# A change to a kernel

A Trainium2 kernel in Tile for eight cores. Each change is traced through the code before it is run; then its result is given, and at the end why.

## The inputs

From the reference program:

~~~python
kernel_name = 'mk_seq_postln_d1_jaxref_r8_73e5c8'
~~~

The reference program's inputs, by name, type and shape, before any split over the cores:

~~~text
L0_attn_x: bfloat16 [2, 1024, 256]
L0_attn_w_dkv: bfloat16 [256, 64]
L0_attn_w_kr: bfloat16 [256, 64]
L0_attn_w_uk: bfloat16 [64, 2048]
L0_attn_w_uv: bfloat16 [64, 2048]
L0_attn_w_dq: bfloat16 [256, 192]
L0_attn_w_qr: bfloat16 [192, 1024]
L0_attn_w_uq: bfloat16 [192, 2048]
L0_attn_w_o: bfloat16 [2048, 256]
L0_ffn_w1: bfloat16 [682, 256]
L0_ffn_w3: bfloat16 [682, 256]
L0_ffn_w2: bfloat16 [256, 682]
~~~

## The kernel

This version passes the check below. Lines that stand in the diff are not repeated here, as marked.

~~~python
import numpy as np
import ml_dtypes
from contextlib import ExitStack
import concourse.bass as bass
import concourse.tile as tile
from concourse import mybir
BF = mybir.dt.bfloat16
HF = mybir.dt.float16
F32 = mybir.dt.float32
ACT = mybir.ActivationFunctionType
ALU = mybir.AluOpType
AX = mybir.AxisListType
S = 1024
D = 256
TOK = 256
HID = 682
HS = 86
# ... lines 18 to 23 stand in the diff
        "L0_attn_x": ("core_a", None, None),
        "L0_attn_w_uq": (None, ALL8),
        "L0_attn_w_uk": (None, ALL8),
        "L0_attn_w_uv": (None, ALL8),
        "L0_attn_w_o": (ALL8, None),
        "L0_ffn_w2": (ALL8, None),
    }
def _tables():
    inv = 1.0 / 10000.0 ** (np.arange(0, 64, 2, dtype=np.float32) / 64.0)
    ang = np.arange(S, dtype=np.float32)[:, None] * inv[None, :].astype(np.float32)
    cc = np.repeat(np.cos(ang).T, 2, axis=0)
    ss = np.repeat(np.sin(ang).T, 2, axis=0)
    ss[0::2] *= -1.0
    full = np.stack([np.concatenate([cc, cc]), np.concatenate([ss, ss])], axis=1)
    keys = np.concatenate([full[0:64, :, 0:512], full[64:128, :, 512:1024]], axis=0)
    return np.ascontiguousarray(full).astype(np.float16), np.ascontiguousarray(keys).astype(np.float16)
def kernel(tc: tile.TileContext, ins: dict, outs: list) -> None:
    nc = tc.nc
    x = ins["L0_attn_x"]
    g = lambda n: ins["L0_attn_" + n]
    f = lambda n: ins["L0_ffn_" + n]
    out = outs[0]
    groups = [list(range(8))]
    full_np, keys_np = _tables()
    table = nc.inline_tensor(full_np, name="rope_tab")
    ktable = nc.inline_tensor(keys_np, name="rope_keys")
    eye_h = nc.inline_tensor(np.eye(128, dtype=np.float16), name="eye_h")
    eye_b = nc.inline_tensor(np.eye(128, dtype=ml_dtypes.bfloat16), name="eye_b")
    mk = np.ones((8, 128), np.float32)
    mk[7, 0:6] = 0.0
    mask_t = nc.inline_tensor(mk, name="mask_t")
# ... lines 55 to 63 stand in the diff
        eyeh = cp.tile([128, 128], HF, name="eyeh")
# ... lines 65 to 103 stand in the diff
        for i, n in enumerate(("w1", "w3")):
            nc.sync.dma_start(out=w13[:, i, :], in_=f(n)[bass.ds(hoff, HS), :])
# ... lines 106 to 136 stand in the diff
        def swap(dst, src, eng):
            d = dst.rearrange("p (i two) -> p i two", two=2)
            v = src.rearrange("p (i two) -> p i two", two=2)
            for b in range(2):
                eng.tensor_copy(d[:, :, b], v[:, :, 1 - b])
        wks = cp.tile([128, 2, 64], BF, name="wks")
# ... lines 143 to 236 stand in the diff
        part_all = cp.tile([128, 8, 3], F32, name="part_all")
# ... lines 238 to 297 stand in the diff
            st = wp.tile([128, 6], F32, name="st")
# ... lines 299 to 377 stand in the diff
~~~

## The check

Each version is built for the chip and then run in the instruction-level simulator with its race detector on. The run must end, and the outputs must be finite and agree with the reference within bounds. A version can fail by a data race, a semaphore race, a deadlock, NaN or inf, wrong values, a read of memory that it has not written, or a refusal by the build. The simulator fills memory that was never written with NaN and refuses most reads of bytes that still belong to an earlier tile. Tile gives a tile its slot at its first write; tiles of one tag take their slots in the order in which the code first writes them, while other ready work may be reordered; a deadlock over slots is found when the kernel is built.

## Change 1, to the kernel above

~~~diff
--- before.py
+++ after.py
@@ -18,6 +18,9 @@
 SHIFT = 60.0
 SCALE = float(1.0 / np.sqrt(np.float32(192.0)))
 EPS = 1e-5
+R_LO = float(np.exp(-80.0))
+R_HI = float(np.exp(60.0))
+BIAS = -SHIFT
 ALL8 = ("core_a", "core_b", "hbm")
 def input_shard_spec():
     return {
@@ -55,9 +58,8 @@
     with ExitStack() as es:
         cp = es.enter_context(tc.sbuf_pool(name="const", bufs=1))
         wp = es.enter_context(tc.sbuf_pool(name="work", bufs=2))
-        ppool = es.enter_context(tc.sbuf_pool(name="pt", bufs=4))
+        ppool = es.enter_context(tc.sbuf_pool(name="pt", bufs=5))
         psS = es.enter_context(tc.psum_pool(name="psS", bufs=2))
-        psA = es.enter_context(tc.psum_pool(name="psA", bufs=1))
         psB = es.enter_context(tc.psum_pool(name="psB", bufs=1))
         xb = [cp.tile([128, 4, 256], BF, name=f"xb{i}") for i in range(2)]
         eyeb = cp.tile([128, 128], BF, name="eyeb")
@@ -65,39 +67,34 @@
         wuqs = cp.tile([128, 2, 256], BF, name="wuqs")
         wuks = cp.tile([64, 256], BF, name="wuks")
         wk = cp.tile([128, 2, 192], BF, name="wk")
-        wdq = cp.tile([128, 2, 256], BF, name="wdq")
+        wdq = cp.tile([128, 2, 192], BF, name="wdq")
         kt = cp.tile([128, 2, 512], HF, name="kt")
         qt = cp.tile([128, 2, TOK], HF, name="qt")
         wqr = cp.tile([128, 1024], BF, name="wqr")
-        wqr2 = cp.tile([128, 1024], BF, name="wqr2")
-        wqr2r = cp.tile([128, 1024], BF, name="wqr2r")
+        wqr2 = cp.tile([64, 1024], BF, name="wqr2")
         wqrs = cp.tile([128, 1024], BF, name="wqrs")
+        wqr2s = cp.tile([64, 1024], BF, name="wqr2s")
         wuvs = cp.tile([64, 256], BF, name="wuvs")
         wos = cp.tile([128, 2, 256], BF, name="wos")
         w13 = cp.tile([HS, 2, 256], BF, name="w13")
         w2s = cp.tile([32, 688], BF, name="w2s")
         xo = cp.tile([128, 2, 256], BF, name="xo")
         mask = cp.tile([128, 1], F32, name="mask")
-        nc.sync.dma_start(out=xb[0][:], in_=x[0, 0:512].rearrange("(t p) d -> p t d", p=128))
-        nc.sync.dma_start(out=xb[1][:], in_=x[0, 512:1024].rearrange("(t p) d -> p t d", p=128))
-        nc.scalar.dma_start(out=eyeb[:], in_=eye_b[:, :])
-        nc.scalar.dma_start(out=wuqs[:, 0, :], in_=g("w_uq")[0:128, :])
-        nc.scalar.dma_start(out=wuqs[0:64, 1, :], in_=g("w_uq")[128:192, :])
-        nc.scalar.dma_start(out=wuqs[64:128, 1, :], in_=g("w_uq")[128:192, :])
-        nc.scalar.dma_start(out=wuks[:], in_=g("w_uk")[:, :])
+        nc.sync.dma_start(out=eyeb[:], in_=eye_b[:, :])
+        nc.scalar.dma_start(out=xb[0][:], in_=x[0, 0:512].rearrange("(t p) d -> p t d", p=128))
+        nc.sync.dma_start(out=wuqs[:, 0, :], in_=g("w_uq")[0:128, :])
+        nc.sync.dma_start(out=wuqs[0:64, 1, :], in_=g("w_uq")[128:192, :])
+        nc.sync.dma_start(out=wuks[:], in_=g("w_uk")[:, :])
+        nc.scalar.dma_start(out=xb[1][:], in_=x[0, 512:1024].rearrange("(t p) d -> p t d", p=128))
+        nc.scalar.dma_start(out=wdq[:], in_=g("w_dq").rearrange("(c p) n -> p c n", p=128))
+        nc.scalar.dma_start(out=wqr[:], in_=g("w_qr")[0:128, :])
         nc.sync.dma_start(out=wk[:, :, 0:64], in_=g("w_kr").rearrange("(c p) n -> p c n", p=128))
         nc.sync.dma_start(out=wk[:, :, 64:128], in_=g("w_dkv").rearrange("(c p) n -> p c n", p=128))
-        nc.scalar.dma_start(out=wdq[:, :, 0:192], in_=g("w_dq").rearrange("(c p) n -> p c n", p=128))
-        nc.sync.dma_start(out=wqr[:], in_=g("w_qr")[0:128, :])
         nc.sync.dma_start(out=kt[:], in_=ktable[:, :, :])
-        nc.sync.dma_start(out=wqr2[0:64, :], in_=g("w_qr")[128:192, :])
-        nc.sync.dma_start(out=wqr2r[64:128, :], in_=g("w_qr")[128:192, :])
         pid = nc.sync.partition_id()
         off = (pid % 4) * TOK
+        nc.sync.dma_start(out=wqr2[:], in_=g("w_qr")[128:192, :])
         nc.sync.dma_start(out=qt[:], in_=table[:, :, bass.ds(off, TOK)])
-        nc.sync.dma_start(out=eyeh[:], in_=eye_h[:, :])
-        nc.sync.dma_start(out=wuvs[:], in_=g("w_uv")[:, :])
-        nc.sync.dma_start(out=wos[:], in_=g("w_o").rearrange("(h p) n -> p h n", p=128))
         hoff = nc.s_assert_within(pid * HS - (pid // 7) * 6, 0, HID - HS,
                                   skip_runtime_bounds_check_because="pid <= 7, and pid // 7 takes the last slice back to HID - HS")
         nc.gpsimd.memset(w2s[:, 602:608], 0.0)
@@ -106,31 +103,50 @@
         nc.sync.dma_start(out=w2s[:, 0:602], in_=f("w2")[:, 0:602])
         nc.sync.dma_start(out=w2s[:, 608:688], in_=f("w2")[:, 602:682])
         nc.sync.dma_start(out=mask[:], in_=mask_t[bass.ds(pid, 1), :].rearrange("a p -> p a"))
+        nc.sync.dma_start(out=wuvs[:], in_=g("w_uv")[:, :])
+        nc.sync.dma_start(out=wos[:], in_=g("w_o").rearrange("(h p) n -> p h n", p=128))
+        nc.sync.dma_start(out=eyeh[:], in_=eye_h[:, :])
         nc.sync.dma_start(out=xo[:], in_=x[0, bass.ds(off, TOK), :].rearrange("(t p) d -> p t d", p=128))
         mhalf = cp.tile([128, 1], F32, name="mhalf")
         nc.gpsimd.memset(mhalf[:], -0.5)
         ones = cp.tile([128, 128], F32, name="ones")
         nc.gpsimd.memset(ones[:], 1.0)
-        nshift = cp.tile([128, 1], F32, name="nshift")
-        nc.gpsimd.memset(nshift[:], -SHIFT)
+        warm = cp.tile([128, 1], F32, name="warm")
+        nc.scalar.activation(warm[:], mhalf[:], ACT.Exp)
         pid_pe = nc.tensor.partition_id()
         off_pe = (pid_pe % 4) * TOK
+        es.enter_context(tc.manual_schedule(engines={mybir.EngineType.PE}))
+        def s_tile(dt=F32):
+            return psS.tile([128, 2, 512], dt, name="ps_s")
+        def bank(tag, shape, dt=F32):
+            return psB.tile(shape, dt, name="ps_" + tag)
         wqk_all = cp.tile([128, 8, 256], HF, name="wqk_all")
         wvo_all = cp.tile([128, 8, 256], HF, name="wvo_all")
         wqk_own = cp.tile([128, 256], HF, name="wqk_own")
-        tT = cp.tile([128, 640], BF, name="tT")
-        p = psA.tile([128, 640], BF, name="ps_a")
+        tT = cp.tile([128, 512], BF, name="tT")
+        xT = cp.tile([128, 2, S], BF, name="xT")
+        def x_t(n):
+            p = s_tile(BF)
+            for c in range(2):
+                for t in range(4):
+                    nc.tensor.transpose(p[:, c, t * 128:(t + 1) * 128], xb[n][:, t, c * 128:(c + 1) * 128], eyeb[:])
+            nc.vector.tensor_copy(xT[:, 0, n * 512:(n + 1) * 512], p[:, 0, :])
+            nc.scalar.copy(xT[:, 1, n * 512:(n + 1) * 512], p[:, 1, :])
+        p = bank("L", [128, 512], BF)
         for h in range(2):
-            for r in range(2):
-                nc.tensor.transpose(p[:, (h * 2 + r) * 128:(h * 2 + r + 1) * 128], wuqs[:, r, h * 128:(h + 1) * 128], eyeb[:])
-            nc.tensor.transpose(p[:, 512 + h * 64:576 + h * 64], wuks[:, h * 128:(h + 1) * 128], eyeb[0:64, 0:64])
+            nc.tensor.transpose(p[:, h * 192:h * 192 + 128], wuqs[:, 0, h * 128:(h + 1) * 128], eyeb[:])
+            nc.tensor.transpose(p[:, h * 192 + 128:h * 192 + 192], wuqs[0:64, 1, h * 128:(h + 1) * 128], eyeb[0:64, 0:64])
+            nc.tensor.transpose(p[:, 384 + h * 64:448 + h * 64], wuks[:, h * 128:(h + 1) * 128], eyeb[0:64, 0:64])
         nc.vector.tensor_copy(tT[:], p[:])
-        p = psB.tile([128, 2, 128], F32, name="ps_l")
-        for r in range(2):
-            for h in range(2):
-                nc.tensor.matmul(p[:, r, (1 - h) * 64:(2 - h) * 64], tT[:, (h * 2 + r) * 128:(h * 2 + r + 1) * 128],
-                                 tT[:, 512 + h * 64:576 + h * 64], start=True, stop=True)
-        nc.vector.tensor_copy(wqk_own[:], p[:].rearrange("p r n -> p (r n)"))
+        x_t(0)
+        p = bank("L", [128, 2, 128])
+        for h in range(2):
+            nc.tensor.matmul(p[:, 0, (1 - h) * 64:(2 - h) * 64], tT[:, h * 192:h * 192 + 128], tT[:, 384 + h * 64:448 + h * 64], start=True, stop=True)
+        for h in range(2):
+            nc.tensor.matmul(p[0:64, 1, (1 - h) * 64:(2 - h) * 64], tT[:, h * 192 + 128:h * 192 + 192], tT[:, 384 + h * 64:448 + h * 64], start=True, stop=True)
+        nc.gpsimd.memset(wqk_own[64:128, 128:256], 0.0)
+        nc.vector.tensor_copy(wqk_own[:, 0:128], p[:, 0, :])
+        nc.vector.tensor_copy(wqk_own[0:64, 128:256], p[0:64, 1, :])
         with tc.collective(replica_groups=groups, shared_outs=[wqk_all[:]], sems=1) as cc:
             inc = cc.remote_dma_broadcast_einops(wqk_all[:], wqk_own[:], remote_sem=cc.sems[0], repeat="R p f -> S p R f")
             cc.wait_inc(cc.sems[0], inc, acquire=[wqk_all[:]])
@@ -143,94 +159,114 @@
         for c in range(2):
             swap(wks[:, c, :], wk[:, c, 0:64], nc.gpsimd)
         nc.gpsimd.tensor_copy(wk[:, :, 128:192], wk[:, :, 64:128])
-        nc.gpsimd.tensor_copy(wdq[:, :, 192:256], wdq[:, :, 128:192])
         for hf in range(2):
             sl = slice(hf * 512, hf * 512 + 512)
             swap(wqrs[:, sl], wqr[:, sl], nc.gpsimd)
-            swap(wqr2[64:128, sl], wqr2r[64:128, sl], nc.gpsimd)
-        xT = cp.tile([128, 2, S], BF, name="xT")
-        for n in range(2):
-            p = psS.tile([128, 2, 512], BF, name="ps_s")
+            swap(wqr2s[:, sl], wqr2[:, sl], nc.gpsimd)
+        x_t(1)
+        cq = cp.tile([128, 2, TOK], HF, name="cq")
+        pc = bank("A", [128, 2, 256])
+        for m, mm in ((0, 128), (1, 64)):
             for c in range(2):
-                for t in range(4):
-                    nc.tensor.transpose(p[:, c, t * 128:(t + 1) * 128], xb[n][:, t, c * 128:(c + 1) * 128], eyeb[:])
-            nc.vector.tensor_copy(xT[:, 0, n * 512:(n + 1) * 512], p[:, 0, :])
-            nc.scalar.copy(xT[:, 1, n * 512:(n + 1) * 512], p[:, 1, :])
-        cq = cp.tile([128, 2, TOK], HF, name="cq")
-        pc = psA.tile([128, 2, 256], F32, name="ps_a")
-        for m in range(2):
-            for c in range(2):
-                nc.tensor.matmul(pc[:, m, :], wdq[:, c, m * 128:(m + 1) * 128], xT[:, c, bass.ds(off_pe, TOK)], start=c == 0, stop=c == 1)
-        nc.vector.tensor_copy(cq[:], pc[:])
+                nc.tensor.matmul(pc[0:mm, m, :], wdq[:, c, m * 128:m * 128 + mm], xT[:, c, bass.ds(off_pe, TOK)], start=c == 0, stop=c == 1)
+        nc.vector.tensor_copy(cq[:, 0, :], pc[:, 0, :])
+        nc.scalar.copy(cq[0:64, 1, :], pc[0:64, 1, :])
         kn = cp.tile([128, S], HF, name="kn")
         kf = cp.tile([128, S], HF, name="kf")
-        pk = psS.tile([128, 2, 512], F32, name="ps_s")
+        pk = s_tile()
         for i, wsrc in enumerate((wk, wks)):
             for c in range(2):
                 for n in range(2):
                     nc.tensor.matmul(pk[n * 64:n * 64 + 64, i, :], wsrc[:, c, 0:64], xT[:, c, n * 512:(n + 1) * 512], start=c == 0, stop=c == 1)
-        pl = psS.tile([128, 2, 512], F32, name="ps_s")
+        ta = wp.tile([128, 2, 512], HF, name="kta")
+        nc.vector.tensor_tensor(out=ta[:], in0=pk[:], in1=kt[:], op=ALU.mult)
+        pl = s_tile()
         for n in range(2):
             for c in range(2):
                 nc.tensor.matmul(pl[:, n, :], wk[:, c, 64:192], xT[:, c, n * 512:(n + 1) * 512], start=c == 0, stop=c == 1)
-        ta = wp.tile([128, 2, 512], HF, name="kta")
-        nc.vector.tensor_tensor(out=ta[:], in0=pk[:], in1=kt[:], op=ALU.mult)
         nc.scalar.copy(kn[64:128, :], pl[64:128].rearrange("p n k -> p (n k)"))
         nc.vector.tensor_tensor(out=kn[0:64, 0:512], in0=ta[0:64, 0], in1=ta[0:64, 1], op=ALU.add)
         nc.vector.tensor_tensor(out=kf[64:128, 512:1024], in0=ta[64:128, 0], in1=ta[64:128, 1], op=ALU.add)
+        nc.scalar.copy(kf[0:64, :], pl[0:64].rearrange("p n k -> p (n k)"))
         nc.vector.tensor_copy(kn[0:64, 512:1024], kf[64:128, 512:1024])
         nc.vector.tensor_copy(kf[64:128, 0:512], kn[0:64, 0:512])
-        nc.scalar.copy(kf[0:64, :], pl[0:64].rearrange("p n k -> p (n k)"))
         v1 = cp.tile([128, 8, 65], HF, name="v1")
         nc.gpsimd.memset(v1[:, :, 64:65], 1.0)
         def values():
-            pv = psB.tile([128, 8, 64], F32, name="ps_l")
+            pv = bank("O", [128, 8, 64])
             for t in range(8):
                 for c in range(2):
                     nc.tensor.matmul(pv[:, t, :], xT[:, c, t * 128:(t + 1) * 128], wk[:, c, 64:128], start=c == 0, stop=c == 1)
             nc.vector.tensor_copy(v1[:, :, 0:64], pv[:])
-        olat = cp.tile([128, 2, 16, 64], HF, name="olat")
-        lsum = cp.tile([128, 2, 16], F32, name="lsum")
-        qs = {}
-        def qprep(j):
-            ab = psA.tile([128, 2, 512], F32, name="ps_a")
+        qh = [cp.tile([128, 2, 2, 2, 128], HF, name=f"qh{m}") for m in range(4)]
+        def rope_q(j, early):
+            m, i = divmod(j, 2)
             sl = slice(j * 128, (j + 1) * 128)
-            nc.tensor.matmul(ab[:, 0, 0:256], wqr[:, sl], cq[:, 0, :], start=True, stop=False)
-            nc.tensor.matmul(ab[:, 1, 0:256], wqrs[:, sl], cq[:, 0, :], start=True, stop=False)
-            nc.tensor.matmul(ab[:, 0, 0:256], wqr2[0:64, sl], cq[0:64, 1, :], start=False, stop=True)
-            nc.tensor.matmul(ab[:, 1, 0:256], wqr2[64:128, sl], cq[64:128, 1, :], start=False, stop=True)
-            pq = psB.tile([128, 256], F32, name="ps_l")
+            if early:
+                ab = s_tile()[:, :, 0:256]
+            else:
+                ab = bank("A", [128, 2, 256])[:]
+            for k, (u, w) in enumerate(((wqr, wqr2), (wqrs, wqr2s))):
+                nc.tensor.matmul(ab[:, k, :], u[:, sl], cq[:, 0, :], start=True, stop=False)
+                nc.tensor.matmul(ab[:, k, :], w[:, sl], cq[0:64, 1, :], start=False, stop=True)
+            tq = wp.tile([128, 2, 256], HF, name="qta")
+            nc.vector.tensor_tensor(out=tq[:], in0=ab, in1=qt[:], op=ALU.mult)
+            for par in range(2):
+                r = slice(par * 64, par * 64 + 64)
+                t = tq[r].rearrange("p k (b q) -> p k b q", b=2)
+                eng = nc.vector if early else nc.gpsimd
+                eng.tensor_tensor(out=qh[m][r, :, par, i, :], in0=t[:, 0], in1=t[:, 1], op=ALU.add)
+        def lat_q(j):
+            m, i = divmod(j, 2)
+            pq = bank("L", [128, 2, 128])
             nc.tensor.matmul(pq[:], wqk_all[:, j, 0:128], cq[:, 0, :], start=True, stop=False)
             nc.tensor.matmul(pq[:], wqk_all[0:64, j, 128:256], cq[0:64, 1, :], start=False, stop=True)
-            tq = wp.tile([128, 2, 256], HF, name="qta")
-            nc.vector.tensor_tensor(out=tq[:], in0=ab[:, :, 0:256], in1=qt[:], op=ALU.mult)
-            q = cp.tile([128, 2, 256], HF, name=f"qh{j}")
-            nc.gpsimd.tensor_tensor(out=q[0:64, 0, :], in0=tq[0:64, 0, :], in1=tq[0:64, 1, :], op=ALU.add)
-            nc.gpsimd.tensor_tensor(out=q[64:128, 1, :], in0=tq[64:128, 0, :], in1=tq[64:128, 1, :], op=ALU.add)
-            nc.vector.tensor_copy(q[64:128, 0, :], pq[64:128, :])
-            nc.vector.tensor_copy(q[0:64, 1, :], pq[0:64, :])
-            qs[j] = q
-        pts = {}
-        def scores(h, b):
-            q = qs[h // 2]
-            k = kn if h % 2 == 0 else kf
-            pt = ppool.tile([128, 8, 128], BF, name="ptile")
-            ps = psS.tile([128, 8, 128], F32, name="ps_s")
-            for kb in range(8):
-                nc.tensor.matmul(ps[:, kb, :], k[:, kb * 128:(kb + 1) * 128], q[:, h % 2, b * 128:(b + 1) * 128], start=True, stop=True)
-            nc.scalar.activation(pt[:], ps[:], ACT.Exp, bias=nshift[:], scale=SCALE)
-            pts[h] = pt
-        def pvmm(j, b):
-            po = psB.tile([128, 2, 65], F32, name="ps_o")
+            nc.vector.tensor_copy(qh[m][64:128, :, 0, i, :], pq[64:128])
+            nc.vector.tensor_copy(qh[m][0:64, :, 1, i, :], pq[0:64])
+        olat = [[cp.tile([128, 2, 2, 64], HF, name=f"olat{b}{m}") for m in range(4)] for b in range(2)]
+        rsum = cp.tile([128, 2, 4, 2, 2], F32, name="rsum")
+        pts, pos, accs, oTs = {}, {}, {}, {}
+        def chunk(i):
+            return i // 16, (i // 4) % 4, (i // 2) % 2, i % 2
+        def scores(i):
+            b, m, par, kh = chunk(i)
+            k = kf if par else kn
+            ps = psS.tile([128, 4, 256], F32, name="ps_s")
+            for kb in range(4):
+                kk = (kh * 4 + kb) * 128
+                nc.tensor.matmul(ps[:, kb, :], k[:, kk:kk + 128], qh[m][:, b, par, :, :].rearrange("p i q -> p (i q)"), start=True, stop=True)
+            pt = ppool.tile([128, 4, 2, 128], BF, name="ptile")
+            nc.scalar.activation(pt[:].rearrange("p k i q -> p k (i q)"), ps[:], ACT.Exp, bias=BIAS, scale=SCALE)
+            pts[i] = pt
+        def normalize(po, b, m, par):
+            l = rsum[:, b, m, par, :]
+            nc.vector.reciprocal(l, po[:, :, 64])
+            nc.vector.tensor_tensor(out=olat[b][m][:, :, par, :], in0=po[:, :, 0:64], in1=l.unsqueeze(2).to_broadcast([128, 2, 64]), op=ALU.mult)
+        def pv(i):
+            b, m, par, kh = chunk(i)
+            if kh == 0:
+                pos[0] = bank("O", [128, 2, 65])
+            po = pos[0]
+            pt = pts.pop(i)
+            for u in range(2):
+                for kb in range(4):
+                    nc.tensor.matmul(po[:, u, :], pt[:, kb, u, :], v1[:, kh * 4 + kb, :], start=kh == 0 and kb == 0 and u == 0, stop=kh == 1 and kb == 3 and u == 1)
+            if kh == 1:
+                normalize(po, b, m, par)
+        def o_t(b, m, tag):
+            p = bank(tag, [128, 2, 128], HF)
             for i in range(2):
-                pt = pts.pop(2 * j + i)
-                for kb in range(8):
-                    nc.tensor.matmul(po[:, i, :], pt[:, kb, :], v1[:, kb, :], start=kb == 0, stop=kb == 7)
-            nc.vector.tensor_copy(lsum[:, b, 2 * j:2 * j + 2], po[:, :, 64])
-            rc = wp.tile([128, 2], F32, name="rc")
-            nc.vector.reciprocal(rc[:], lsum[:, b, 2 * j:2 * j + 2])
-            nc.vector.tensor_tensor(out=olat[:, b, 2 * j:2 * j + 2, :], in0=po[:, :, 0:64],
-                                    in1=rc[:].unsqueeze(2).to_broadcast([128, 2, 64]), op=ALU.mult)
+                nc.tensor.transpose(p[:, i, :], olat[b][m][:, i].rearrange("p h l -> p (h l)"), eyeh[:])
+            oT = wp.tile([128, 2, 128], HF, name="oT")
+            nc.vector.tensor_copy(oT[:], p[:])
+            oTs[b, m] = oT
+        def proj(b, m):
+            if m == 0:
+                accs[b] = bank("C", [128, 256])
+                nc.tensor.matmul(accs[b][:], eyeb[:], xo[:, b, :], start=True, stop=False)
+            oT = oTs.pop((b, m))
+            for i in range(2):
+                nc.tensor.matmul(accs[b][:], oT[:, i, :], wvo_all[:, 2 * m + i, :], start=False, stop=m == 3 and i == 1)
         sc = cp.tile([128, 8], F32, name="sc")
         neg = cp.tile([128, 3], F32, name="neg")
         part = cp.tile([128, 3], F32, name="part")
@@ -238,60 +274,63 @@
         ffn_own = cp.tile([128, 536], BF, name="ffn_own")
         ffn_all = cp.tile([128, 8, 536], BF, name="ffn_all")
         w13T = cp.tile([128, 4, 688], BF, name="w13T")
-        def prep_wvo():
-            wuvT = cp.tile([128, 128], BF, name="wuvT")
-            p = psB.tile([128, 128], BF, name="ps_o")
+        wuvT = cp.tile([128, 128], BF, name="wuvT")
+        wvo_own = cp.tile([128, 256], HF, name="wvo_own")
+        q13 = cp.tile([HS, 2, 256], BF, name="q13")
+        q2 = cp.tile([32, 688], BF, name="q2")
+        def gather(dst, src):
+            with tc.collective(replica_groups=groups, shared_outs=[dst[:]], sems=1) as cc:
+                inc = cc.remote_dma_broadcast_einops(dst[:], src[:], remote_sem=cc.sems[0], repeat="R p f -> S p R f")
+                cc.wait_inc(cc.sems[0], inc, acquire=[dst[:]])
+        def abs_sums():
+            nc.gpsimd.memset(part[:], 0.0)
+            ab = wp.tile([128, 688], BF, name="abscr")
+            for i in range(2):
+                nc.scalar.activation(ab[0:HS, 0:256], w13[:, i, :], ACT.Abs, accum_out=part[0:HS, i:i + 1])
+            nc.scalar.activation(ab[0:32, :], w2s[:], ACT.Abs, accum_out=part[0:32, 2:3])
+            nc.vector.tensor_scalar(out=part[:, 0:2], in0=part[:, 0:2], scalar1=mask[:, 0:1], scalar2=None, op0=ALU.mult)
+            gather(part_all, part)
+        def wvo_a():
+            p = bank("L", [128, 128], BF)
             for h in range(2):
                 nc.tensor.transpose(p[:, h * 64:h * 64 + 64], wuvs[:, h * 128:(h + 1) * 128], eyeb[0:64, 0:64])
             nc.vector.tensor_copy(wuvT[:], p[:])
-            p = psB.tile([128, 256], F32, name="ps_o")
+        def wvo_b():
+            p = bank("L", [128, 256])
             for h in range(2):
                 nc.tensor.matmul(p[h * 64:h * 64 + 64, :], wuvT[:, h * 64:h * 64 + 64], wos[:, h, :], start=True, stop=True)
-            wvo_own = cp.tile([128, 256], HF, name="wvo_own")
             nc.vector.tensor_copy(wvo_own[:], p[:])
-            nc.gpsimd.memset(part[:], 0.0)
-            with nc.allow_low_precision(reason="fp32 sums"):
-                for i in range(2):
-                    nc.vector.tensor_reduce(part[0:HS, i:i + 1], w13[:, i, :], axis=AX.X, op=ALU.add, apply_absolute_value=True)
-                nc.vector.tensor_reduce(part[0:32, 2:3], w2s[:], axis=AX.X, op=ALU.add, apply_absolute_value=True)
-            nc.vector.tensor_scalar(out=part[:, 0:2], in0=part[:, 0:2], scalar1=mask[:, 0:1], scalar2=None, op0=ALU.mult)
-            with tc.collective(replica_groups=groups, shared_outs=[wvo_all[:], part_all[:]], sems=1) as cc:
-                inc = cc.remote_dma_broadcast_einops(wvo_all[:], wvo_own[:], remote_sem=cc.sems[0], repeat="R p f -> S p R f")
-                inc += cc.remote_dma_broadcast_einops(part_all[:], part[:], remote_sem=cc.sems[0], repeat="R p f -> S p R f")
-                cc.wait_inc(cc.sems[0], inc, acquire=[wvo_all[:], part_all[:]])
-        def prep_ffn():
+            gather(wvo_all, wvo_own)
+        def scales():
             tot = wp.tile([128, 3], F32, name="tot")
             nc.vector.tensor_reduce(tot[:], part_all[:].rearrange("p r k -> p k r"), axis=AX.X, op=ALU.add)
-            p3 = psB.tile([128, 3], F32, name="ps_o")
+            p3 = bank("L", [128, 3])
             nc.tensor.matmul(p3[:], ones[:], tot[:], start=True, stop=True)
             nc.vector.tensor_scalar(out=sc[:, 0:3], in0=p3[:], scalar1=1.0 / (HID * D), scalar2=None, op0=ALU.mult)
             nc.vector.tensor_scalar(out=sc[:, 3:6], in0=sc[:, 0:3], scalar1=0.5, scalar2=None, op0=ALU.mult)
             nc.vector.tensor_scalar(out=neg[:], in0=sc[:, 0:3], scalar1=-0.5, scalar2=None, op0=ALU.mult)
             nc.vector.tensor_tensor(out=sc[:, 6:7], in0=sc[:, 0:1], in1=sc[:, 1:2], op=ALU.mult)
             nc.vector.tensor_tensor(out=sc[:, 6:7], in0=sc[:, 6:7], in1=sc[:, 5:6], op=ALU.mult)
-            q13 = cp.tile([HS, 2, 256], BF, name="q13")
-            q2 = cp.tile([32, 688], BF, name="q2")
             for i, (src, dst, n) in enumerate(((w13[:, 0, :], q13[:, 0, :], HS), (w13[:, 1, :], q13[:, 1, :], HS), (w2s[:], q2[:], 32))):
                 lo = wp.tile([128, 688], BF, name="lo")
                 m = src.shape[1]
                 nc.vector.tensor_scalar(out=lo[0:n, 0:m], in0=src, scalar1=neg[0:n, i:i + 1], scalar2=None, op0=ALU.is_lt)
-                nc.vector.tensor_scalar(out=dst, in0=src, scalar1=sc[0:n, 3 + i:4 + i], scalar2=None, op0=ALU.is_gt)
-                nc.vector.tensor_tensor(out=dst, in0=dst, in1=lo[0:n, 0:m], op=ALU.subtract)
-            p = psB.tile([128, 4, HS], BF, name="ps_o")
+                nc.vector.scalar_tensor_tensor(out=dst, in0=src, scalar=sc[0:n, 3 + i:4 + i], in1=lo[0:n, 0:m], op0=ALU.is_gt, op1=ALU.subtract)
+        def ffn_a():
+            p = bank("L", [128, 4, HS], BF)
             for i in range(2):
                 for c in range(2):
                     nc.tensor.transpose(p[:, c * 2 + i, :], q13[:, i, c * 128:(c + 1) * 128], eyeb[0:HS, 0:HS])
             nc.vector.tensor_copy(ffn_own[:, 0:344], p[:].rearrange("p a b -> p (a b)"))
-            p = psB.tile([128, 6, 32], BF, name="ps_o")
+        def ffn_b():
+            p = bank("L", [128, 6, 32], BF)
             for k in range(6):
                 m = min(128, 688 - k * 128)
                 nc.tensor.transpose(p[0:m, k, :], q2[:, k * 128:k * 128 + m], eyeb[0:32, 0:32])
             nc.gpsimd.memset(ffn_own[:, 504:536], 0.0)
             nc.vector.tensor_copy(ffn_own[:, 344:504], p[:, 0:5, :].rearrange("p a b -> p (a b)"))
             nc.vector.tensor_copy(ffn_own[0:48, 504:536], p[0:48, 5, :])
-            with tc.collective(replica_groups=groups, shared_outs=[ffn_all[:]], sems=1) as cc:
-                inc = cc.remote_dma_broadcast_einops(ffn_all[:], ffn_own[:], remote_sem=cc.sems[0], repeat="R p f -> S p R f")
-                cc.wait_inc(cc.sems[0], inc, acquire=[ffn_all[:]])
+            gather(ffn_all, ffn_own)
             for a in range(4):
                 nc.gpsimd.tensor_copy(w13T[:, a, :].rearrange("p (r h) -> p r h", r=8), ffn_all[:, :, a * HS:(a + 1) * HS])
         def layernorm(dst, src):
@@ -299,79 +338,92 @@
             mv = wp.tile([128, 2], F32, name="mv")
             nc.vector.bn_stats(st[:], src)
             nc.vector.bn_aggr(mv[:], st[:])
+            rs = wp.tile([128, 1], F32, name="rs")
             ve = wp.tile([128, 1], F32, name="ve")
             nc.vector.tensor_scalar(out=ve[:], in0=mv[:, 1:2], scalar1=EPS, scalar2=None, op0=ALU.add)
-            rs = wp.tile([128, 1], F32, name="rs")
             nc.gpsimd.tensor_tensor(out=rs[:], in0=ve[:], in1=mhalf[:, 0:1], op=ALU.pow)
             nc.vector.tensor_scalar(out=dst, in0=src, scalar1=mv[:, 0:1], scalar2=rs[:], op0=ALU.subtract, op1=ALU.mult)
-        every = [cp.tile([128, 8, 256], BF, name=f"every{b}") for b in range(2)]
-        def tail(b):
-            oT = wp.tile([128, 8, 128], HF, name="oT")
-            p = psA.tile([128, 8, 128], HF, name="ps_a")
-            for j in range(8):
-                nc.tensor.transpose(p[:, j, :], olat[:, b, 2 * j:2 * j + 2, :].rearrange("p h l -> p (h l)"), eyeh[:])
-            nc.vector.tensor_copy(oT[:], p[:])
-            p = psA.tile([128, 256], F32, name="ps_a")
-            for j in range(8):
-                nc.tensor.matmul(p[:], oT[:, j, :], wvo_all[:, j, :], start=j == 0, stop=j == 7)
-            xa = wp.tile([128, 256], F32, name="xa")
-            nc.vector.tensor_tensor(out=xa[:], in0=p[:], in1=xo[:, b, :], op=ALU.add)
-            x1 = wp.tile([128, 256], F32, name="x1")
-            layernorm(x1[:], xa[:])
+        every = [cp.tile([128, 8, 256], BF, name="every0"), cp.tile([128, 8, 264], BF, name="every1")]
+        y = [cp.tile([128, 256], BF, name="y0"), cp.tile([128, 264], BF, name="y1")]
+        st8 = {}
+        def t_norm(b):
             x1h = wp.tile([128, 256], HF, name="x1h")
-            nc.vector.tensor_copy(x1h[:], x1[:])
+            layernorm(x1h[:], accs[b][:])
+            st8[b, "x1h"] = x1h
+        def t_tr(b):
             x1T = wp.tile([128, 2, 128], HF, name="x1T")
-            p = psB.tile([128, 2, 128], HF, name="ps_l")
+            p = bank("L", [128, 2, 128], HF)
             for c in range(2):
-                nc.tensor.transpose(p[:, c, :], x1h[:, c * 128:(c + 1) * 128], eyeh[:])
+                nc.tensor.transpose(p[:, c, :], st8[b, "x1h"][:, c * 128:(c + 1) * 128], eyeh[:])
             nc.vector.tensor_copy(x1T[:], p[:])
-            gT = wp.tile([128, 6, 128], BF, name="gT")
-            th = wp.tile([128, 6, 128], F32, name="th")
-            for half in range(2):
-                p = psA.tile([128, 2, 512], F32, name="ps_a")
-                for kk in range(3):
-                    k = half * 3 + kk
-                    m = min(128, 688 - k * 128)
-                    for i in range(2):
-                        for c in range(2):
-                            nc.tensor.matmul(p[0:m, i, kk * 128:(kk + 1) * 128], w13T[:, c * 2 + i, k * 128:k * 128 + m], x1T[:, c, :], start=c == 0, stop=c == 1)
-                for (lo, hi, m) in ((0, 3, 128),) if half == 0 else ((0, 2, 128), (2, 3, 48)):
-                    hs = slice(half * 3 + lo, half * 3 + hi)
-                    h1 = p[0:m, 0, lo * 128:hi * 128].rearrange("p (k t) -> p k t", t=128)
-                    h3 = p[0:m, 1, lo * 128:hi * 128].rearrange("p (k t) -> p k t", t=128)
-                    nc.scalar.activation(th[0:m, hs, :], h1, ACT.Tanh, scale=sc[0:m, 3:4])
-                    nc.vector.scalar_tensor_tensor(out=th[0:m, hs, :], in0=th[0:m, hs, :], scalar=1.0, in1=h1, op0=ALU.add, op1=ALU.mult)
-                    nc.vector.tensor_tensor(out=gT[0:m, hs, :], in0=th[0:m, hs, :], in1=h3, op=ALU.mult)
-            p = psB.tile([128, 256], F32, name="ps_l")
+            st8[b, "x1T"] = x1T
+            st8[b, "gT"] = wp.tile([128, 6, 128], BF, name="gT")
+        def t_up(b, n, wide):
+            x1T, gT = st8[b, "x1T"], st8[b, "gT"]
+            p = s_tile()[:, :, 0:256] if wide else bank("A", [128, 2, 256])[:]
+            for kk in range(2):
+                k = n * 2 + kk
+                m = min(128, 688 - k * 128)
+                for i in range(2):
+                    for c in range(2):
+                        nc.tensor.matmul(p[0:m, i, kk * 128:(kk + 1) * 128], w13T[:, c * 2 + i, k * 128:k * 128 + m], x1T[:, c, :], start=c == 0, stop=c == 1)
+            th = wp.tile([128, 2, 128], F32, name="th")
+            for (lo, hi, m) in ((0, 2, 128),) if n < 2 else ((0, 1, 128), (1, 2, 48)):
+                h1 = p[0:m, 0, lo * 128:hi * 128].rearrange("p (k t) -> p k t", t=128)
+                h3 = p[0:m, 1, lo * 128:hi * 128].rearrange("p (k t) -> p k t", t=128)
+                nc.scalar.activation(th[0:m, lo:hi, :], h1, ACT.Tanh, scale=sc[0:m, 3:4])
+                nc.vector.scalar_tensor_tensor(out=th[0:m, lo:hi, :], in0=th[0:m, lo:hi, :], scalar=1.0, in1=h1, op0=ALU.add, op1=ALU.mult)
+                nc.vector.scalar_tensor_tensor(out=gT[0:m, 2 * n + lo:2 * n + hi, :], in0=th[0:m, lo:hi, :], scalar=sc[0:m, 6:7], in1=h3, op0=ALU.mult, op1=ALU.mult)
+        def t_down(b):
+            gT = st8[b, "gT"]
+            p = bank("L", [128, 256])
+            nc.tensor.matmul(p[:], eyeh[:], st8[b, "x1h"][:], start=True, stop=False)
             for k in range(6):
                 m = min(128, 688 - k * 128)
-                nc.tensor.matmul(p[:], gT[0:m, k, :], ffn_all[0:m, :, 344 + k * 32:376 + k * 32], start=k == 0, stop=k == 5)
-            xa = wp.tile([128, 256], F32, name="xa")
-            nc.vector.scalar_tensor_tensor(out=xa[:], in0=p[:], scalar=sc[:, 6:7], in1=x1[:], op0=ALU.mult, op1=ALU.add)
-            y = cp.tile([128, 256], BF, name=f"y{b}")
-            layernorm(y[:], xa[:])
-            with tc.collective(replica_groups=groups, shared_outs=[every[b][:]], sems=1) as cc:
-                inc = cc.remote_dma_broadcast_einops(every[b][:], y[:], remote_sem=cc.sems[0], repeat="R p f -> S p R f")
-                cc.wait_inc(cc.sems[0], inc, acquire=[every[b][:]])
-            nc.sync.dma_start(out=out[:, :, :].flatten_outer_dims().rearrange("(r b p) n -> b p r n", r=8, b=2)[b], in_=every[b][:])
-        qprep(0)
+                nc.tensor.matmul(p[:], gT[0:m, k, :], ffn_all[0:m, :, 344 + k * 32:376 + k * 32], start=False, stop=k == 5)
+            layernorm(y[b][:, 0:256], p[:])
+        def flags():
+            ok = wp.tile([128, 16, 2], F32, name="ok")
+            l = rsum[:].rearrange("p b m h i -> p (b m h i)")
+            o = ok[:].rearrange("p a b -> p (a b)")
+            nc.vector.tensor_scalar(out=o, in0=l, scalar1=R_LO, scalar2=None, op0=ALU.is_ge)
+            nc.vector.scalar_tensor_tensor(out=o, in0=l, scalar=R_HI, in1=o, op0=ALU.is_le, op1=ALU.mult)
+            with nc.allow_low_precision(reason="0 or 1"):
+                nc.vector.tensor_reduce(y[1][:, 256:257], o, axis=AX.X, op=ALU.min)
+        def send(b):
+            gather(every[b], y[b])
+            nc.sync.dma_start(out=out[:, :, :].flatten_outer_dims().rearrange("(r b p) n -> b p r n", r=8, b=2)[b], in_=every[b][:, :, 0:256])
+        rope_q(0, True)
         values()
-        for j in range(8):
-            scores(2 * j, 0)
-            if j + 1 < 8:
-                qprep(j + 1)
-            scores(2 * j + 1, 0)
-            if j > 0:
-                pvmm(j - 1, 0)
-            if j == 2:
-                prep_wvo()
-            if j == 4:
-                prep_ffn()
-        for j in range(8):
-            scores(2 * j, 1)
-            scores(2 * j + 1, 1)
-            pvmm((j - 1) % 8, 0 if j == 0 else 1)
-            if j == 1:
-                tail(0)
-        pvmm(7, 1)
-        tail(1)
+        rope_q(1, True)
+        rope_q(2, True)
+        rope_q(3, True)
+        for j in range(4):
+            lat_q(j)
+        scores(0)
+        scores(1)
+        abs_sums()
+        fill = {
+            0: [(rope_q, 4, False)], 1: [(lat_q, 4)], 2: [(rope_q, 5, False)], 3: [(lat_q, 5), (wvo_a,)],
+            4: [(rope_q, 6, False)], 5: [(lat_q, 6), (wvo_b,)], 6: [(rope_q, 7, False)], 7: [(lat_q, 7)],
+            8: [(scales,)], 9: [(o_t, 0, 0, "A")], 10: [(ffn_a,)], 11: [(o_t, 0, 1, "A"), (ffn_b,)], 12: [(proj, 0, 0)],
+            13: [(o_t, 0, 2, "A"), (proj, 0, 1)], 15: [(proj, 0, 2)],
+            17: [(o_t, 0, 3, "A")], 18: [(proj, 0, 3), (t_norm, 0)], 20: [(o_t, 1, 0, "A")], 21: [(t_tr, 0)],
+            22: [(t_up, 0, 0, False)], 23: [(proj, 1, 0)], 24: [(t_up, 0, 1, False), (o_t, 1, 1, "L")],
+            25: [(proj, 1, 1)], 26: [(t_up, 0, 2, False)], 28: [(t_down, 0)], 29: [(o_t, 1, 2, "A"), (send, 0)], 30: [(proj, 1, 2)],
+        }
+        for i in range(32):
+            if i + 2 < 32:
+                scores(i + 2)
+            for fn, *a in fill.get(i, ()):
+                fn(*a)
+            pv(i)
+        o_t(1, 3, "A")
+        proj(1, 3)
+        t_norm(1)
+        t_tr(1)
+        for n in range(3):
+            t_up(1, n, True)
+        flags()
+        t_down(1)
+        send(1)
~~~

### Trace

1. The diff, hunk by hunk.
 - Constants: `R_LO`, `R_HI` and `BIAS` are new.
 - Pools: `pt` goes to 5 buffers and `psA` is dropped.
 - Loads: `wdq` is 192 wide, `wqr2` and `wqr2s` have 64 rows, and the DMA queues and their order move. `nshift` is replaced by the immediate `BIAS`, and `warm` is new.
 - PE order: `tc.manual_schedule(engines={mybir.EngineType.PE})` is new, with `s_tile` and `bank(tag)`. `tT` is repacked to 512 columns and `wqk_own` is written in parts.
 - Projections: `x_t`, `cq`, `kn`/`kf`, `values`, `rope_q`, `lat_q`, and `qh[m]` as `[128, 2, 2, 2, 128]`.
 - Attention: 32 chunks, `pv` into tag O, `normalize`, `o_t`, and `proj` into tag C.
 - FFN preparation: `abs_sums` uses ScalarE; the gathers are split.
 - Tail: `t_*` pieces, `y[1]` and `every[1]` widened to 264 columns, `flags`, `send`, and the `fill` table.

2. PSUM space. `ps_s` holds `[128, 2, 512]` F32, 4096 bytes or two banks, times 2 slots: 4 banks. `psB` has the tags L, A, O and C, one bank each. The largest are `[128, 2, 256]` and `[128, 8, 64]` F32, both 2048 bytes. The total is 8 banks, exactly what exists.

3. Weight product. For h = 0 and 1 the transposes fill columns 0:128, 128:192, 192:320, 320:384, then 384:448 and 448:512, so `tT` is complete. The second product writes only `p[0:64, 1, ...]`. Are rows 64:128 of `wqk_own[:, 128:256]` left unset before the broadcast? `nc.gpsimd.memset(wqk_own[64:128, 128:256], 0.0)` writes them, so the broadcast source is whole.

4. `cq`. Rows 64:128 of its second half are unwritten, because `pc[0:mm, m, :]` has mm = 64 there. Its readers are `cq[0:64, 1, :]` in `rope_q` and `lat_q`; none touches the upper rows. The m = 1 start clears the bits of m = 0, but that group has already stopped and its data remain.

5. Accumulation in `pv`. Can two regions in one bank share one start? At kh=0, u=0, kb=0 the start clears the bank's bits. At u=1, kb=0 the flag is false and the bits of columns 65:130 are clear, so the matmul overwrites. At kh=1 every bit is set and everything adds. The PSUM page of the Trainium skill describes exactly this idiom of one clearing matmul per bank with disjoint columns. The last matmul, kh=1, u=1, kb=3, stops the group. Values hold.

6. Score operands. Chunk 0 is b=0, m=0, par=0, kh=0; chunk 13 is m=3, par=0, kh=1; chunk 31 is b=1, m=3, par=1, kh=1. Chunk 8 first needs m=2, and `scores(8)` is written at i=6, after `rope_q(4)`, `lat_q(4)`, `rope_q(5)` and `lat_q(5)` at i=0..3. Chunk 12 is written at i=10, after head pairs 6 and 7 finish at i=7. For par=0 the rope rows are 0:64 and the latent rows 64:128, matching `kn`; par=1 matches `kf`. All sources precede their readers.

7. Slots under fixed PE order. Does some tile wait for a later release? `ptile` has at most three live among five. Tag O is opened at even i and read out at odd i. `oT` has two slots: (0,0) at i=9, (0,1) at i=11, and (0,2) at i=13 after `proj(0,0)` at i=12 frees the first. Tag C goes from block 0, read by `t_norm(0)` at i=18, to block 1 at i=23. At i=24 `t_up` uses A while `o_t` uses L. `olat[0][3]` is finished by chunk 15 and read at i=17; `olat[1][2]` is finished at chunk 27 and read at i=29. No cycle appears.

8. Operands. `normalize` and both `scalar_tensor_tensor` calls in `t_up` have one PSUM tensor input each. GpSimd's addition in `rope_q` reads `tq` and writes `qh`, both SBUF. The `flags` reduction to BF16 is inside `allow_low_precision`. Is `bias=BIAS` acceptable? The ScalarE page of the Trainium skill allows an immediate scale and bias, so the hardware form is legal; how the builder encodes it is not printed.

9. FFN arithmetic. `sc[:, 6:7]` moves into `gT`, so the sum in `t_down` equals the former scaled sum, and `eyeh` times `x1h` adds the residual. The residual is rounded to fp16, a small change. `part` is zeroed before the Abs accumulations, and the padding of `w2s` stays zeroed. `ffn_own` is complete: columns 0:344 and 344:504 come from full transposes, 504:536 from the memset plus 48 rows.

10. The last broadcast. `y` is `cp.tile([128, 256], BF, name="y0")` and `cp.tile([128, 264], BF, name="y1")`. Which lines write `y1`? `layernorm(y[b][:, 0:256], p[:])` covers columns 0 to 255. `nc.vector.tensor_reduce(y[1][:, 256:257], ...)` covers column 256. That gives 257 of 264 columns. Columns 257 to 263, 14 bytes on each of 128 partitions, need another writer; the printed code has no memset of `y1` and no copy into it. The hidden stretches lie inside the diff, so no unseen line fills them.

11. Who reads those columns? `send(1)` calls `gather(every[1], y[1])`, whose call is `cc.remote_dma_broadcast_einops(dst[:], src[:], ...)`. The slice `src[:]` is all 264 columns, so the remote DMA on every core reads seven never-written columns and sends them to eight receivers. The final store takes `every[b][:, :, 0:256]`, which keeps the unset bytes out of `out`. It does not remove the broadcast's own read. `y1` is in a one-buffer pool under its own name, so the bytes are simply fresh memory, NaN in the simulator. The other gathered sources, `wqk_own`, `part`, `wvo_own`, `ffn_own` and `y0`, are whole.

12. Weighing. Attention, PSUM sharing and slot order close. The unset read at `send(1)` occurs on every schedule and every core. The immediate bias at the build is only a possibility. If the DMA's transport of NaN were not examined, the output would be clean, since only 256 columns leave. The forecast is a read of memory never written, in the broadcast of `y1`.

Verdict before the run: it reads memory that it has not written, or goes out of bounds (chance of passing: 27 in 100).

### Result

The version read memory that it had not written, or went out of bounds.

~~~text
concourse.bass_interp.WorkerFailure: Worker process crashed during simulation: 1 (exit code 1), 2 (exit code 1), 3 (exit code 1), 4 (exit code 1), 5 (exit code 1), 6 (exit code 1), 7 (exit code 1), 8 (exit code 1)
Worker 1 raised RuntimeError: Attempt to read data for sbuf tensor y1_287 (id: 67) accessed memory that's partially uninitialized
(The other workers' errors are in this exception's `raised`, and on stderr.)
~~~

## Trying a fix

Steps 10 and 11 already found this fault: the message's `y1_287` is the `[128, 264]` tile `y1`, of which `layernorm` and `flags` write 257 columns while `send(1)` broadcasts all 264. A repair can write columns 257 to 263 before that broadcast; one memset beside the allocation does so.

~~~diff
--- before.py
+++ after.py
@@ -346,4 +346,5 @@
         every = [cp.tile([128, 8, 256], BF, name="every0"), cp.tile([128, 8, 264], BF, name="every1")]
         y = [cp.tile([128, 256], BF, name="y0"), cp.tile([128, 264], BF, name="y1")]
+        nc.gpsimd.memset(y[1][:, 256:264], 0.0)
         st8 = {}
         def t_norm(b):
~~~

The memset fills columns 256 to 263, `flags` then overwrites column 256, and `layernorm` fills 0 to 255, so all 264 columns are written before the broadcast reads them. No space is added, and Tile orders the two writes of column 256. The kernel had reached the last broadcast when it failed, so little remains hidden: the final store, the values, and races reported late. Chance of passing: 86 in 100.

The patched version passed the check.

The pass confirms that the seven unset columns were the fault and that no further one stood behind it for this checker; the patched version was not run on a chip. It cures the fault: every byte that `send(1)` broadcasts is now written. It gives up only one small GpSimd memset. The other gathered sources are written whole.

## Why change 1 failed

The deciding rule is that most reads of bytes never written are refused. It comes from the stated check and the message, and it applies to the source of a `repeat=` broadcast whatever the receivers later store. With `repeat=` the broadcast is a push, so each core reads its own source. Before the change each `y` tile was 256 columns wide and `layernorm(y[:], xa[:])` wrote all of it.

On a chip the broadcast would carry stale bytes, but the store takes `every[b][:, :, 0:256]`, and no printed line uses columns 256 onwards of `every[1]`. By the code the output is unharmed; only the checker objects (not run).

The trace in hindsight. The forecast was right, and by the right cause. Step 10 decided it by counting 257 of 264 columns; step 11 supplied the reader, `src[:]`, and noted that the store keeps those bytes out of `out`. Both hold.

Recounted: step 2's 8 banks, step 3's 512 columns and step 10's 14 bytes hold. Step 7's "at most three live among five" also holds, since `scores(i + 2)` precedes `pv(i)`.

Step 8 left the immediate `bias=BIAS` open. The run reached simulation, and the patched version leaves that line alone and passes, so the build accepts it. That same pass settles the slot order of step 7 for this checker.

To carry over. When a tile that is broadcast whole is widened for an extra column, count the columns written against the width sent, padding included, even if the receiver stores only a part.
